# A change to a kernel

A Trainium2 kernel in raw Bass. Each change is traced through the code before it is run; then its result is given, and at the end why.

## The inputs

From the reference program:

~~~python
kernel_name = 'mk_vit_tower_cls_d2_tok_img256_r4_d49b25'
~~~

The reference program's inputs, by name, type and shape:

~~~text
x: float32 [32, 3, 64, 64]
cls_tok: float32 [1, 1, 64]
L0_tok_W: float32 [64, 768]
L0_tok_b: float32 [64]
L0_attn_W_qk: float32 [2, 64, 64]
L0_attn_b_qk: float32 [2, 64]
L0_attn_W_v: float32 [64, 64]
L0_attn_b_v: float32 [64]
L0_attn_gamma: float32 [64]
L0_attn_beta: float32 [64]
L0_ffn_W_fx: float32 [64, 512]
L0_ffn_b_fx: float32 [512]
L0_ffn_W_x: float32 [64, 512]
L0_ffn_b_x: float32 [512]
L0_ffn_W_slice: float32 [64, 64]
L0_ffn_b_slice: float32 [64]
L0_ffn_W_q: float32 [64, 64]
L0_ffn_W_k: float32 [64, 64]
L0_ffn_W_v: float32 [64, 64]
L0_ffn_W_out: float32 [512, 64]
L0_ffn_b_out: float32 [64]
L0_ffn_temperature: float32 [1, 8, 1, 1]
L1_attn_Wq: float32 [64, 64]
L1_attn_Wk: float32 [64, 64]
L1_attn_Wv: float32 [64, 64]
L1_attn_Wo: float32 [64, 64]
L1_ffn_gate_w: float32 [64, 16]
L1_ffn_gate_b: float32 [16]
L1_ffn_w1: float32 [16, 64, 128]
L1_ffn_w2: float32 [16, 64, 128]
L1_ffn_w3: float32 [16, 128, 64]
~~~

## The kernel

This version passes the check below. Parts that the changes do not touch are left out, as marked.

~~~python
from contextlib import ExitStack
import concourse.bass as bass
from concourse import mybir
F32 = mybir.dt.float32
F32R = mybir.dt.float32r
ALU = mybir.AluOpType
ACT = mybir.ActivationFunctionType
AX_X = mybir.AxisListType.X
EPS = 1e-5
def vit_tower_kernel(nc, x, cls_tok, tok_W, tok_b, a0_W_qk, a0_b_qk, a0_W_v, a0_b_v, a0_gamma, a0_beta,
                     f0_W_fx, f0_b_fx, f0_W_x, f0_b_x, f0_W_slice, f0_b_slice, f0_W_q, f0_W_k, f0_W_v,
                     f0_W_out, f0_b_out, f0_temperature, a1_Wq, a1_Wk, a1_Wv, a1_Wo,
                     f1_gate_w, f1_gate_b, f1_w1, f1_w2, f1_w3, out):
    B, C, IMG, _ = x.shape
    D = cls_tok.shape[2]
    PATCH = 16
    HP = IMG // PATCH
    N = HP * HP + 1
    G = 6
    R = G * N
    NT = -(-B // G)
    TP = NT * R
    T = B * N
    H = f0_temperature.shape[1]
    HH = H // 2
    S = f0_W_slice.shape[1]
    E, _, HID = f1_w1.shape
    A = D + 1
    HALF = T // 2
    XC = HALF // N
    FIRST = (512 // R) * R
    IH = 8
    NCH = C * PATCH // IH
    assert D == 64 and S == 64 and B * HP == 128 and R <= 128 and HID == 128 and C == 3
    LOW = 32
    rows = [min(G, B - t * G) * N for t in range(NT)]
    imgs = [min(G, B - t * G) for t in range(NT)]
    pairs = [n // 2 for n in imgs]
    with ExitStack() as ctx:
        def sb(name, shape, dt=F32):
            return ctx.enter_context(nc.sbuf_tensor(name, shape, dt))
        def sem(name):
            return ctx.enter_context(nc.semaphore(name))
        bank = [ctx.enter_context(nc.psum_tensor(f"bank{i}", [128, 512], F32)) for i in range(8)]
        region = sb("region", [128, 2 * G * H * S])
        XIN, PIX = C * PATCH * IMG, 2 * 512
        CH = HP * 128
        xin = region[:, 0:XIN].rearrange("p (c n) -> p c n", c=C)
        pixT = region[:, XIN:XIN + PIX].rearrange("p (k n) -> p k n", k=2)
        tokw = region[0:D, XIN + PIX:XIN + PIX + C * PATCH * PATCH]
# ... lines 51 to 67 left out
        wout = sb("wout", [128, HH, D])
# ... lines 69 to 79 left out
        same = sb("same", [R, R])
        causal = sb("causal", [R, R])
# ... lines 82 to 87 left out
        wfxT = sb("wfxT", [128, HH, 2, D])
        wxT = sb("wxT", [128, HH, 2, D])
# ... lines 90 to 93 left out
        qT = sb("qT", [128, HH, 2, D])
        kT = sb("kT", [128, HH, 2, D])
        gramh, graml = (sb(n, [128, H, 2 * D], F32R) for n in ("gramh", "graml"))
        wvo = sb("wvo", [128, HH, D])
# ... lines 98 to 110 left out
        xT = sb("xT", [A, TP])
        xS = sb("xS", [2 * D, TP], F32R)
# ... lines 113 to 115 left out
        smT = sb("smT", [D, TP])
        q0T = sb("q0T", [D, TP])
        qsT = sb("qsT", [D, TP])
        v0 = sb("v0", [R, NT, D])
# ... lines 120 to 125 left out
        bnc = sb("bnc", [D, 1])
        att = sb("att", [R, NT, R])
# ... lines 128 to 133 left out
        nsum = sb("nsum", [128, 2, HH, G])
        nrec = sb("nrec", [128, 2, HH, G])
        snT = sb("snT", [128, 3, HH, R])
# ... lines 137 to 143 left out
        rT = sb("rT", [128, 2, HH, R])
        pT = sb("pT", [R, 2, H, R])
        vox = sb("vox", [R, 2, H, D])
# ... lines 147 to 162 left out
        with ExitStack() as early:
            t1h, t1l = (early.enter_context(nc.sbuf_tensor(n, [2 * D, H, T], F32R)) for n in ("t1h", "t1l"))
# ... lines 165 to 167 left out
        names = """x_in0 x_in1 x_in2 tokw_in a0_in f0_in l1_in moe_in w12_in small_in fx_in ident const late
            tokwT_ps tokwT_sb re_even re_odd pix_ps pix_even pix_odd tok_ps tok_sb htm_ps h_upd
            wT_ps wT_sb ab_ps ab_sb pick gram_ps gram_hi gram_sb ws_ps ws_sb ws_hi ws_lo rt wvo_ps wvo_sb vo_ps vo_hi vo_sb l1_ps l1_sb l1b_ps l1b_sb
            ln_st ln_mv ln_cen ln_std ln_rstd ln_xn ln_ps ln_xT
            k_ps q_ps v_ps k_max k_sub k_exp k_sum k_rec k_sm q_sb v_sb sm_ps sm_sb vexp_d vexp_p lam_ps bn_st bn_mv bn_std
            bn_rstd bn_a bn_m bn_c q_scaled at_ps at_sb ao_ps
            t1_ps t1_hi t1_lo s_ps s_max s_sub s_exp s_sum s_rec s_w n_sum n_eps n_rec s_n m_ps m_sb z_ps z_sb sn_ps snT_sb
            l_ps u_max u_sub u_exp u_sum u_rec u_w et_ps et_sb r_ps r_sb p_ps p_sb vo_ps2 vo_sb2 o_ps o_sb ot_ps
# ... lines 176 to 187 left out
        def _(sp):
            xv = x.rearrange("b c (hp i) w -> c b hp (i w)", hp=HP)
            sp.dma_start(tokw[:, :], tok_W).then_inc(s["tokw_in"], 16)
            for c in range(C):
                for b0 in range(0, B, B // 4):
                    sp.dma_start(xin[b0 * HP:(b0 + B // 4) * HP, c, :], xv[c, b0:b0 + B // 4]).then_inc(s[f"x_in{c}"], 16)
            for group, loads in (
# ... lines 195 to 198 left out
                               (wv2[:, 0, :], f0_W_v), (wv2[:, 1, :], f0_W_v))),
                    ("a0_in", ((wk_a[0:D, :], a0_W_qk[1]), (wk_a[D:A, :], a0_b_qk[1:2, :]),
                               (wq_a[0:D, :], a0_W_qk[0]), (wq_a[D:A, :], a0_b_qk[0:1, :]),
                               (wv_a[0:D, :], a0_W_v), (wv_a[D:A, :], row(a0_b_v)))),
                    ("f0_in", ((wq2[0:D, :], f0_W_q), (wq2[D:128, :], f0_W_q), (wk2[0:D, :], f0_W_k), (wk2[D:128, :], f0_W_k),
                               (wout[:, :, :], f0_W_out.rearrange("(a p) d -> p a d", p=128)),
                               (wslice[0:D, :], f0_W_slice), (wslice[D:128, :], f0_W_slice),
                               (bslice[0:1, :], row(f0_b_slice)), (bslice[D:D + 1, :], row(f0_b_slice)),
                               (temp[:, :], f0_temperature.rearrange("a h b c -> a (h b c)").to_broadcast([128, H])))),
                    ("l1_in", ((l1q[:, :], a1_Wq), (l1k[:, :], a1_Wk), (l1v[:, :], a1_Wv), (l1o[:, :], a1_Wo),
                               (gate_a[0:D, :], f1_gate_w), (gate_a[D:A, :], row(f1_gate_b)))),
# ... lines 210 to 216 stand in the diff
            sp.wait_ge(s["e_res"], 1)
            ov = out.rearrange("b n d -> (b n) d")
            full = NT - 1
            sp.dma_start(ov[0:full * R, :].rearrange("(t p) d -> p t d", p=R), xn[:, 0:full, :]).then_inc(s["stored"], 16)
            sp.dma_start(ov[full * R:T, :], xn[0:rows[full], full, :]).then_inc(s["stored"], 16)
            sp.wait_ge(s["stored"], 32)
        def reorder(k, engine, copy, done):
            c, ih = divmod(k, PATCH // IH)
            engine.wait_ge(s[f"x_in{c}"], 4 * 16)
            if k >= 2:
                engine.wait_ge(s["pix_ps"], k - 1)
# ... lines 228 to 231 left out
        def _(act):
            def evac(dst, src):
                return nc.scalar.activation(dst, src, ACT.Copy)
# ... lines 235 to 253 left out
            def layernorm(k, while_waiting=lambda: None):
                tables(ACT.Sqrt)
                act.wait_ge(s["ln_mv"], (k + 1) * NT)
                nc.scalar.activation(std[:, :].unsqueeze(2), lmv[:, :, 1:2], ACT.Sqrt, bias=EPSC[0:R, 0:1]).then_inc(s["ln_std"], 1)
# ... lines 258 to 260 left out
                evac(xT[0:D, 0:FIRST], bank[6][0:D, 0:FIRST]).then_inc(s["ln_xT"], 1)
            def twice(ps):
                return ps[:, 0:HH * D].rearrange("p (k d) -> p k d", k=HH).unsqueeze(2).to_broadcast([128, HH, 2, D])
# ... lines 264 to 270 left out
            def folded_second():
# ... lines 272 to 276 left out
                evac(wvo[:, :, :], bank[5][:, 0:HH * D].rearrange("p (k d) -> p k d", k=HH)).then_inc(s["wvo_sb"], 1)
            def folded_third():
                act.wait_ge(s["gram_ps"], 1)
                for i in range(2):
                    evac(gramh[:, i::2, :], bank[i][:, :].rearrange("p (k d) -> p k d", k=HH)).then_inc(s["gram_hi"], 1)
            def folded_fourth():
                act.wait_ge(s["vo_ps"], 1)
                for i in range(2):
                    evac(voh[:, i::2, :], bank[2 + i][:, 0:HH * D].rearrange("p (k d) -> p k d", k=HH)).then_inc(s["vo_hi"], 1)
            layernorm(0, folded_first)
            for i in range(2):
                act.wait_ge(s["q_ps"], i + 1)
                evac(q0T[:, i * HALF:(i + 1) * HALF], bank[2 + i][0:D, 0:HALF]).then_inc(s["q_sb"], 1)
            act.wait_ge(s["v_ps"], 1)
            evac(v0[:, :, :], bank[4][0:R, 0:NT * D].rearrange("p (t d) -> p t d", t=NT)).then_inc(s["v_sb"], 1)
# ... lines 292 to 301 left out
            evac(xS[0:D - 1, 0:FIRST], bank[6][0:D - 1, 0:FIRST]).then_inc(s["x_hi"], 1)
            folded_fourth()
            def product_parts(n):
                i, hd = divmod(n, H)
                act.wait_ge(s["t1_ps"], n + 1)
                evac(t1h[:, hd, i * HALF:(i + 1) * HALF], bank[3 + n % 4][:, 0:HALF]).then_inc(s["t1_hi"], 1)
# ... lines 308 to 317 left out
            def blocks(t):
# ... lines 319 to 322 left out
                for i in range(2):
                    for j in range(2):
                        src, dst = (slice(a * S, (a + 1) * S) for a in (i, j))
                        def view(a):
                            return a.rearrange("p k (q i n) -> p k q i n", q=G // 2, i=2)[:, :, 0:np_, j, :]
                        evac(view(etx[dst, t % 3, i::2, :]),
                             view(bank[3][src, 0:HH * R].rearrange("p (k r) -> p k r", k=HH))).then_inc(s["et_sb"], 1)
            def spread_z(t, p):
                if not (0 <= t < NT and p < pairs[t]):
                    return
                act.wait_ge(s["z_ps"], t + 1)
                if t >= 2:
                    act.wait_ge(s["l_ps"], sum(pairs[0:t - 1]))
                for i in (2 * p, 2 * p + 1):
                    nc.scalar.activation(zx[0:rows[t], t % 2, i, :], bank[7][0:rows[t], :], ACT.Copy,
                                         scale=imgmask[0:rows[t], i:i + 1]).then_inc(s["z_sb"], 1)
# ... lines 339 to 343 left out
            def values(t):
                act.wait_ge(s["vo_ps2"], t + 1)
                if t >= 2:
                    act.wait_ge(s["o_ps"], t - 1)
                evac(vox[0:rows[t], t % 2], bank[0][0:rows[t], :].rearrange("p (h d) -> p h d", h=H)).then_inc(s["vo_sb2"], 1)
            def slice_attention_exp(t, p):
                if 0 <= t < NT and p < pairs[t]:
                    u = sum(pairs[0:t]) + p
                    act.wait_ge(s["u_sub"], u + 1)
                    if t >= 2:
                        act.wait_ge(s["r_ps"], t - 1)
                    nc.scalar.activation(fe[:, t % 2, p], lg[:, u % 2], ACT.Exp).then_inc(s["u_exp"], 1)
# ... lines 356 to 362 stand in the diff
                act.wait_ge(s["o_ps"], t + 1)
                nc.scalar.activation(hT0[:, t * R:t * R + rows[t]], bank[4][0:D, 0:rows[t]], ACT.Identity,
                                     bias=bout[:, 0:1]).then_inc(s["o_sb"], 1)
# ... lines 366 to 381 stand in the diff
                slice_attention_exp(i - 2, 2)
                spread_z(i - 1, 2)
                if i < NT:
                    blocks(i)
                if i >= 3:
                    o_out(i - 3)
            layernorm(2)
            for i in range(2):
                act.wait_ge(s["t_ps"], i + 1)
                evac(qsT[:, i * HALF:(i + 1) * HALF], bank[i][0:D, 0:HALF]).then_inc(s["t_sb"], 1)
            act.wait_ge(s["v_ps"], 2)
            evac(vt1[:, :, :], bank[4][0:R, 0:NT * D].rearrange("p (t d) -> p t d", t=NT)).then_inc(s["v_sb"], 1)
            layernorm(3)
            evac(xS[0:D, 0:FIRST], bank[6][0:D, 0:FIRST]).then_inc(s["x_hi"], 1)
# ... lines 396 to 415 left out
        def _(pool):
# ... lines 417 to 423 left out
            def select(t, pattern, base, mult, op, value, what="const"):
                link(nc.gpsimd.affine_select(out=t, in_=t, pattern=pattern, base=base, channel_multiplier=mult,
# ... lines 426 to 437 left out
            fill(xT[D:A, :], 1.0)
            for pad in (hT0, smT, q0T, qsT):
# ... lines 440 to 443 left out
            same3 = same[:, :].rearrange("p (i n) -> p i n", i=G)
            fill(same[:, :], 1.0)
# ... lines 446 to 449 left out
            causal3 = causal[:, :].rearrange("p (i n) -> p i n", i=G)
# ... lines 451 to 457 left out
            for t in range(0, NT, 2):
# ... lines 459 to 461 left out
                nc.gpsimd.tensor_tensor(vexp[:, 0], v0[:, t:t + 1, :].to_broadcast([R, G, D]),
                                        imgmask[:, :].unsqueeze(2).to_broadcast([R, G, D]), ALU.mult).then_inc(s["vexp_p"], 1)
            def weights(t):
                pool.wait_ge(s["s_rec"], t + 1)
                if t >= 2:
                    pool.wait_ge(s["et_ps"], t - 1)
                rt = rows[t]
                nc.gpsimd.tensor_tensor(sw[0:rt, t % 2], sexp[0:rt, t % 2],
                                        srec[0:rt, t, :].unsqueeze(2).to_broadcast([rt, H, S]), ALU.mult).then_inc(s["s_w"], 1)
            def scaled(t):
                for p in range(pairs[t]):
                    pool.wait_ge(s["u_rec"], sum(pairs[0:t]) + p + 1)
                    nc.gpsimd.tensor_tensor(fe[:, t % 2, p], fe[:, t % 2, p],
                                            urec[:, t % 2, p, :].unsqueeze(2).to_broadcast([128, H, S]), ALU.mult).then_inc(s["u_w"], 1)
            for i in range(NT + 2):
                if i < NT:
# ... lines 478 to 484 stand in the diff
            for j, (wi, hi, lo) in enumerate(((w1, w1h, w1l), (w2, w2h, w2l))):
                pool.wait_ge(s["w_hi"], j + 1)
                nc.gpsimd.tensor_tensor(lo[:, :, :], wi[:, :, :], hi[:, :, :].bitcast(F32), ALU.subtract).then_inc(s["w_lo"], 1)
        @block.vector
        def _(dve):
            def cp(dst, src):
                return nc.vector.tensor_copy(dst, src)
            dve.wait_ge(s["const"], CONSTS)
            dve.wait_ge(s["ident"], 2)
            nc.vector.tensor_tensor(pick[:, :], ident[0:LOW + E, 0:E], ident[0:LOW + E, LOW:LOW + E], ALU.add).then_inc(s["pick"], 1)
            nc.vector.tensor_copy(dispT[0:LOW, :], ident[0:LOW, LOW:LOW + 1].to_broadcast([LOW, TP])).then_inc(s["d_zero"], 1)
            nc.vector.tensor_copy(xS[D // 2:D, :], ONE[D // 2:D, 0:1].to_broadcast([D // 2, TP])).then_inc(s["x_pad"], 1)
            nc.vector.tensor_copy(xS[D + D // 2:2 * D, :], ident[D + D // 2:2 * D, 0:1].to_broadcast([D // 2, TP])).then_inc(s["x_pad"], 1)
# ... lines 498 to 504 left out
            cp(hT0[:, 0:T].rearrange("p (b n) -> p b n", n=N)[:, :, 0:1],
               cls[:, 0:1].unsqueeze(1).to_broadcast([D, B, 1])).then_inc(s["tok_sb"], 1)
            dve.wait_ge(s["htm_ps"], 1)
            cp(h[:, :, :], bank[3][0:R, 0:NT * D].rearrange("p (t d) -> p t d", t=NT)).then_inc(s["h_upd"], 1)
            def layernorm(k, while_waiting=lambda: None):
# ... lines 510 to 516 left out
                nc.vector.tensor_tensor(xc[:, :, :], h[:, :, :], lmv[:, :, 0:1].to_broadcast([R, NT, D]),
# ... lines 518 to 522 left out
                nc.vector.tensor_tensor(xn[:, :, :], xc[:, :, :], rstd[:, :].unsqueeze(2).to_broadcast([R, NT, D]),
                                        ALU.mult).then_inc(s["ln_xn"], 1)
                while_waiting()
                dve.wait_ge(s["ln_ps"], k + 1)
                cp(xT[0:D, FIRST:TP], bank[7][0:D, 0:TP - FIRST]).then_inc(s["ln_xT"], 1)
            layernorm(0)
            for i in range(2):
# ... lines 530 to 533 left out
                nc.vector.tensor_tensor(kexp[:, i * HALF:(i + 1) * HALF].rearrange("p (b n) -> p b n", n=N),
                                        bank[i][0:D, 0:HALF].rearrange("p (b n) -> p b n", n=N),
                                        kmax[:, i * XC:(i + 1) * XC].unsqueeze(2).to_broadcast([D, XC, N]),
# ... lines 537 to 543 left out
            nc.vector.tensor_tensor(smT[:, 0:T].rearrange("p (b n) -> p b n", n=N), kv,
                                    krec[:, :].unsqueeze(2).to_broadcast([D, B, N]), ALU.mult).then_inc(s["k_sm"], 1)
            for t in range(NT + 1):
                if t < NT and t % 2:
# ... lines 548 to 550 left out
                    nc.vector.tensor_tensor(vexp[:, 1], v0[:, t:t + 1, :].to_broadcast([R, G, D]),
                                            imgmask[:, :].unsqueeze(2).to_broadcast([R, G, D]), ALU.mult).then_inc(s["vexp_d"], 1)
# ... lines 553 to 560 left out
            nc.vector.tensor_tensor(bna[:, :], gamma[:, :], bnr[:, :], ALU.mult).then_inc(s["bn_a"], 1)
            dve.wait_ge(s["bn_a"], 1)
            nc.vector.tensor_tensor(bnm[:, :], mv[:, 0:1], bna[:, :], ALU.mult).then_inc(s["bn_m"], 1)
            dve.wait_ge(s["bn_m"], 1)
            nc.vector.tensor_tensor(bnc[:, :], beta[:, :], bnm[:, :], ALU.subtract).then_inc(s["bn_c"], 1)
            dve.wait_ge(s["q_sb"], 2)
            nc.vector.tensor_scalar(qsT[:, 0:T], q0T[:, 0:T], bna[:, 0:1], None, ALU.mult).then_inc(s["q_scaled"], 1)
            def split_tokens(j, feats):
                dve.wait_ge(s["ln_ps"], 2 * j + 2)
                cp(xS[0:feats, FIRST:TP], bank[7][0:feats, 0:TP - FIRST]).then_inc(s["x_hi_last"], 1)
                dve.wait_ge(s["x_hi_last"], j + 1)
                nc.vector.tensor_tensor(xS[D:D + feats, FIRST:TP], bank[7][0:feats, 0:TP - FIRST],
                                        xS[0:feats, FIRST:TP].bitcast(F32), ALU.subtract).then_inc(s["x_lo"], 1)
# ... lines 574 to 589 stand in the diff
                                        ALU.add).then_inc(s["h_upd"], 1)
            dve.wait_ge(s["f0_in"], 10 * 16)
            nc.vector.tensor_scalar(rtemp[:, :], temp[:, :], 0.1, 5.0, ALU.max, ALU.min).then_inc(s["rt"], 1)
            dve.wait_ge(s["rt"], 1)
            nc.vector.reciprocal(rtemp[:, :], rtemp[:, :]).then_inc(s["rt"], 1)
            dve.wait_ge(s["rt"], 2)
            dve.wait_ge(s["ws_ps"], 1)
# ... lines 597 to 603 stand in the diff
            nc.vector.tensor_tensor(wsl[:, :, :], ws[:, :, :], wsh[:, :, :].bitcast(F32), ALU.subtract).then_inc(s["ws_lo"], 1)
            def folded_low():
                for i in range(2):
                    dve.wait_ge(s["gram_hi"], i + 1)
                    nc.vector.tensor_tensor(graml[:, i::2, :], bank[i][:, :].rearrange("p (k d) -> p k d", k=HH),
                                            gramh[:, i::2, :].bitcast(F32), ALU.subtract).then_inc(s["gram_sb"], 1)
            def values_low():
                for i in range(2):
                    dve.wait_ge(s["vo_hi"], i + 1)
                    nc.vector.tensor_tensor(vol[:, i::2, :], bank[2 + i][:, 0:HH * D].rearrange("p (k d) -> p k d", k=HH),
                                            voh[:, i::2, :].bitcast(F32), ALU.subtract).then_inc(s["vo_sb"], 1)
            dve.wait_ge(s["ao_ps"], 1)
# ... lines 616 to 619 left out
            def product_parts(n):
                i, hd = divmod(n, H)
                dve.wait_ge(s["t1_hi"], n + 1)
                nc.vector.tensor_tensor(t1l[:, hd, i * HALF:(i + 1) * HALF], bank[3 + n % 4][:, 0:HALF],
                                        t1h[:, hd, i * HALF:(i + 1) * HALF].bitcast(F32), ALU.subtract).then_inc(s["t1_lo"], 1)
            def slice_softmax(t):
                rt = rows[t]
                ps = bank[0][0:rt, :].rearrange("p (h g) -> p h g", h=H)
                dve.wait_ge(s["s_ps"], t + 1)
                nc.vector.tensor_reduce(smax[0:rt, t, :], ps, AX_X, ALU.max).then_inc(s["s_max"], 1)
# ... lines 630 to 632 left out
                nc.vector.tensor_tensor(sexp[0:rt, t % 2], ps, smax[0:rt, t, :].unsqueeze(2).to_broadcast([rt, H, S]),
                                        ALU.subtract).then_inc(s["s_sub"], 1)
            def slice_sum(t):
                rt = rows[t]
                dve.wait_ge(s["s_exp"], t + 1)
                nc.vector.tensor_reduce(ssum[0:rt, t, :], sexp[0:rt, t % 2], AX_X, ALU.add).then_inc(s["s_sum"], 1)
                dve.wait_ge(s["s_sum"], t + 1)
                nc.vector.reciprocal(srec[0:rt, t, :], ssum[0:rt, t, :]).then_inc(s["s_rec"], 1)
            def norms(t):
                rt, im = rows[t], imgs[t]
                ps = bank[3][:, 0:HH * R].rearrange("p (k i n) -> p k i n", k=HH, i=G)[:, :, 0:im, :]
                dve.wait_ge(s["et_ps"], t + 1)
                nc.vector.tensor_reduce(nsum[:, t % 2, :, 0:im], ps, AX_X, ALU.add).then_inc(s["n_sum"], 1)
                dve.wait_ge(s["n_sum"], t + 1)
                nc.vector.tensor_scalar(nsum[:, t % 2, :, 0:im], nsum[:, t % 2, :, 0:im], EPS, None, ALU.add).then_inc(s["n_eps"], 1)
                dve.wait_ge(s["n_eps"], t + 1)
# ... lines 649 to 663 stand in the diff
                        same[0:rt, 0:rt].unsqueeze(1).to_broadcast([rt, HH, rt]), ALU.mult).then_inc(sb_sem, 1)
            def slice_attention_softmax(t, p):
                if 0 <= t < NT and p < pairs[t]:
                    u = sum(pairs[0:t]) + p
                    ps = bank[5 + u % 2][:, :].rearrange("p (h g) -> p h g", h=H)
                    dve.wait_ge(s["l_ps"], u + 1)
                    nc.vector.tensor_reduce(umax[:, t, p, :], ps, AX_X, ALU.max).then_inc(s["u_max"], 1)
                    dve.wait_ge(s["u_max"], u + 1)
                    if u >= 2:
                        dve.wait_ge(s["u_exp"], u - 1)
                    nc.vector.tensor_tensor(lg[:, u % 2], ps, umax[:, t, p, :].unsqueeze(2).to_broadcast([128, H, S]),
                                            ALU.subtract).then_inc(s["u_sub"], 1)
            def slice_attention_sum(t, p):
                if 0 <= t < NT and p < pairs[t]:
                    u = sum(pairs[0:t]) + p
                    dve.wait_ge(s["u_exp"], u + 1)
                    nc.vector.tensor_reduce(usum[:, t % 2, p, :], fe[:, t % 2, p], AX_X, ALU.add).then_inc(s["u_sum"], 1)
                    dve.wait_ge(s["u_sum"], u + 1)
                    nc.vector.reciprocal(urec[:, t % 2, p, :], usum[:, t % 2, p, :]).then_inc(s["u_rec"], 1)
            for i in range(NT + 3):
                if i < NT:
                    slice_softmax(i)
                if i == 0:
                    product_parts(0)
                    product_parts(1)
                slice_attention_softmax(i - 2, 0)
                if i < NT:
                    slice_sum(i)
                if i == 0:
                    for n in range(2, 2 * H):
                        product_parts(n)
                slice_attention_softmax(i - 2, 1)
                slice_attention_sum(i - 2, 0)
# ... lines 697 to 706 stand in the diff
                    mask_pairs(s["m_ps"], mm, (slice(0, HH), slice(HH, H)), s["m_sb"], i, s["z_ps"])
            dve.wait_ge(s["ot_ps"], 1)
# ... lines 709 to 715 stand in the diff
            split_tokens(1, D)
            steps = [0]
            def step(ins):
                steps[0] += 1
                ins.then_inc(s["g_step"], 1)
                dve.wait_ge(s["g_step"], steps[0])
            gps = bank[3][0:R, 0:NT * E].rearrange("p (t e) -> p t e", t=NT)
            def over(a):
                return a[:, :].unsqueeze(2).to_broadcast([R, NT, E])
            ranks = rev[:, :].unsqueeze(1).to_broadcast([R, NT, E])
            dve.wait_ge(s["g_ps"], 1)
# ... lines 727 to 729 left out
            step(nc.vector.scalar_tensor_tensor(out=gc[:, :, :], in0=gd[:, :, :], scalar=0.0, in1=ranks, op0=ALU.is_ge, op1=ALU.mult))
            step(nc.vector.tensor_reduce(gr[:, :], gc[:, :, :], AX_X, ALU.max))
            step(nc.vector.tensor_tensor(gs1[:, :, :], gc[:, :, :], over(gr), ALU.is_equal))
            step(nc.vector.scalar_tensor_tensor(out=gd2[:, :, :], in0=gs1[:, :, :], scalar=-1e30, in1=gd[:, :, :], op0=ALU.mult, op1=ALU.add))
            step(nc.vector.tensor_reduce(gr[:, :], gd2[:, :, :], AX_X, ALU.max))
            step(nc.vector.tensor_tensor(gs2[:, :, :], gd2[:, :, :], over(gr), ALU.is_equal))
            step(nc.vector.tensor_tensor(gc[:, :, :], gs2[:, :, :], ranks, ALU.mult))
# ... lines 737 to 740 left out
            step(nc.vector.tensor_tensor(gw[:, :, :], gs2[:, :, :], ge[:, :, :], ALU.mult))
            step(nc.vector.tensor_reduce(gr[:, :], gw[:, :, :], AX_X, ALU.add))
            step(nc.vector.reciprocal(gr[:, :], gr[:, :]))
            nc.vector.tensor_tensor(gw[:, :, :], gw[:, :, :], over(gr), ALU.mult).then_inc(s["g_disp"], 1)
            def hidden(n):
                dve.wait_ge(s["e_silu"], n + 1)
                dve.wait_ge(s["e2_ps"], n + 1)
                nc.vector.tensor_tensor(hid[:, n % RING, :], silu[:, n % RING, :], bank[2 + n % 2][:, 0:HALF], ALU.mult).then_inc(s["e_hid"], 1)
            def weighted(n):
# ... lines 750 to 753 left out
                nc.vector.tensor_tensor(hidw[:, n % RING, :], hid[:, n % RING, :], bank[4 + n % 2][:, 0:HALF], ALU.mult).then_inc(s["e_w"], 1)
# ... lines 755 to 767 left out
        def _(pe):
            def mm_(o, l, r, start=True, stop=True):
                return nc.tensor.matmul(o, l, r, start=start, stop=stop)
# ... lines 771 to 777 left out
            heads = [(hd // 2, slice((hd % 2) * D, (hd % 2 + 1) * D)) for hd in range(H)]
            def once(w):
                return w.rearrange("p a d -> p (a d)")
            def fold_first():
                pe.wait_ge(s["fx_in"], 6 * 16)
                pe.wait_ge(s["const"], CONSTS)
                for b_, w in ((0, wfx_a), (1, wx_a)):
                    for k in range(HH):
                        last = mm_(bank[b_][:, k * D:(k + 1) * D], w[:, k * 128:(k + 1) * 128], fold[:, :])
                    last.then_inc(s["wT_ps"], 1)
                tr(bank[2][:, 0:D], wv2[:, :, :].rearrange("p a d -> p (a d)"), D).then_inc(s["wT_ps"], 1)
            def fold_second():
                pe.wait_ge(s["f0_in"], 10 * 16)
                for b_, w in ((6, wq2), (7, wk2)):
                    for k, half in heads:
                        last = mm_(bank[b_][half, k * D:(k + 1) * D], w[half, :], wfxT[half, k, 0, :])
                    last.then_inc(s["ab_ps"], 1)
                for k, half in heads:
                    last = mm_(bank[5][half, k * D:(k + 1) * D], wvT[half, :], wout[half, k, :])
                last.then_inc(s["wvo_ps"], 1)
            def fold_logits():
                pe.wait_ge(s["ab_sb"], 2)
                for i in range(2):
                    half = slice(i * D, (i + 1) * D)
                    mm_(bank[6 + i][:, 0:HH * S], pickb[i * D:i * D + 1, :],
                        bslice[i * D:i * D + 1, :].unsqueeze(1).to_broadcast([1, HH, S]), True, False)
                    for k in range(HH):
                        last = mm_(bank[6 + i][:, k * S:(k + 1) * S], once(wxT[half, k, :, :]), wslice[half, :], False, k == HH - 1)
                last.then_inc(s["ws_ps"], 1)
            def fold_grams():
                for hd, (k, half) in enumerate(heads):
                    last = mm_(bank[hd % 2][:, k * 2 * D:(k + 1) * 2 * D], once(kT[half, k, :, :]), once(qT[half, k, :, :]))
                last.then_inc(s["gram_ps"], 1)
            def fold_values():
                pe.wait_ge(s["wvo_sb"], 1)
                for hd, (k, half) in enumerate(heads):
                    last = mm_(bank[2 + hd % 2][:, k * D:(k + 1) * D], once(wfxT[half, k, :, :]), wvo[half, k, :])
                last.then_inc(s["vo_ps"], 1)
            def fold_layer1():
                pe.wait_ge(s["l1_in"], 6 * 16)
                mm_(bank[4][0:D, 0:D], l1q[:, :], l1k[:, :])
                tr(bank[4][0:D, D:2 * D], l1o[:, :], D).then_inc(s["l1_ps"], 1)
                pe.wait_ge(s["l1_sb"], 2)
                mm_(bank[5][0:D, 0:D], l1v[:, :], l1oT[:, :]).then_inc(s["l1b_ps"], 1)
# ... lines 822 to 824 left out
            for k in range(NCH + 1):
# ... lines 826 to 832 left out
                if k >= 1:
                    pe.wait_ge(pixels(k - 1), (k - 1) // 2 + 1)
                    mm_(bank[2][0:D, :], tokwT[:, k - 1, :], pixT[:, (k - 1) % 2, :], k == 1, k == NCH).then_inc(s["tok_ps"], 1)
# ... lines 836 to 839 left out
            def layernorm(k):
                pe.wait_ge(s["ln_xn"], k + 1)
                for t in range(NT):
                    b_, c0 = (6, t * R) if t < NT - 1 else (7, 0)
                    last = tr(bank[b_][0:D, c0:c0 + R], xn[:, t, :], R)
# ... lines 845 to 850 left out
            for i in range(2):
                mm_(bank[i][0:D, 0:HALF], wk_a[:, :], xT[:, i * HALF:(i + 1) * HALF]).then_inc(s["k_ps"], 1)
            for t in range(NT):
                last = mm_(bank[4][0:R, t * D:(t + 1) * D], xT[:, t * R:(t + 1) * R], wv_a[:, :])
            last.then_inc(s["v_ps"], 1)
            for i in range(2):
                mm_(bank[2 + i][0:D, 0:HALF], wq_a[:, :], xT[:, i * HALF:(i + 1) * HALF]).then_inc(s["q_ps"], 1)
# ... lines 858 to 860 left out
            for t in range(NT):
                last = tr(bank[5][0:R, t * D:(t + 1) * D], smT[:, t * R:(t + 1) * R], D)
            last.then_inc(s["sm_ps"], 1)
            pe.wait_ge(s["sm_sb"], 1)
            pe.wait_ge(s["q_sb"], 2)
            for t in range(NT):
                if t % 2:
                    pe.wait_ge(s["vexp_d"], t // 2 + 1)
                else:
                    pe.wait_ge(s["vexp_p"], t // 2 + 1)
                if t >= 4:
                    pe.wait_ge(s["bn_st"], t - 3)
                mm_(bank[t % 4][0:D, 0:imgs[t] * D], sm[:, t, :],
                    vexp[:, t % 2, 0:imgs[t], :]).then_inc(s["lam_ps"], 1)
# ... lines 875 to 891 stand in the diff
            layernorm(1)
            fold_values()
            pe.wait_ge(s["h_upd"], 2)
            fold_layer1()
            def flat(w):
                return w[:, :, :].rearrange("p h d -> p (h d)")
            def token_product_operands():
                for n in range(2 * H):
                    i, hd = divmod(n, H)
                    if n >= 4:
                        pe.wait_ge(s["t1_lo"], n - 3)
                    cols = slice(i * HALF, (i + 1) * HALF)
                    mm_(bank[3 + n % 4][:, 0:HALF], gramh[:, hd, :], xS[:, cols], True, False)
                    mm_(bank[3 + n % 4][:, 0:HALF], graml[:, hd, :], xS[:, cols], False, True).then_inc(s["t1_ps"], 1)
# ... lines 906 to 910 left out
            def slots(t):
                return slice(t * R, t * R + rows[t])
            def slice_logits(t):
# ... lines 914 to 917 left out
                mm_(bank[0][0:rows[t], :], xS[:, slots(t)], flat(wsh), True, False)
                mm_(bank[0][0:rows[t], :], xS[:, slots(t)], flat(wsl), False, True).then_inc(s["s_ps"], 1)
            def weights_T(t):
                rt = rows[t]
# ... lines 922 to 924 left out
                elif t >= 1:
                    pe.wait_ge(s["et_sb"], 4 * t)
                for k in range(HH):
                    last = tr(bank[3][:, k * R:k * R + rt], sw[0:rt, t % 2, 2 * k:2 * k + 2, :].rearrange("p h g -> p (h g)"), rt)
                last.then_inc(s["et_ps"], 1)
            def token_products(t):
                rt = rows[t]
                if t >= 3:
                    pe.wait_ge(s["p_sb"], 2 * (t - 2))
                elif t >= 1:
                    pe.wait_ge(s["m_sb"], 2 * t)
# ... lines 936 to 943 stand in the diff
                pe.wait_ge(s["m_sb"], 2 * (t + 1))
                if t >= 1:
                    pe.wait_ge(s["z_sb"], sum(imgs[0:t]))
                for hd in range(H):
                    last = mm_(bank[7][0:rt, hd * S:(hd + 1) * S], mm[0:rt, t % 2, hd, 0:rt], sn[0:rt, t % 2, hd, :])
                last.then_inc(s["z_ps"], 1)
            def slices(t):
                rt = rows[t]
                pe.wait_ge(s["snT_sb"], t + 1)
                if t >= 3:
                    pe.wait_ge(s["o_sb"], t - 2)
                elif t >= 1:
                    pe.wait_ge(s["s_n"], t)
                for k in range(HH):
                    last = tr(bank[4][0:rt, k * 2 * S:(k + 1) * 2 * S], snT[:, t % 3, k, 0:rt], 128)
                last.then_inc(s["sn_ps"], 1)
            def logits(t, p):
                if 0 <= t < NT and p < pairs[t]:
                    rt = rows[t]
                    pe.wait_ge(s["z_sb"], sum(imgs[0:t]) + 2 * p + 2)
                    u = sum(pairs[0:t]) + p
                    if u >= 2:
                        pe.wait_ge(s["u_sub"], u - 1)
                    for hd in range(H):
                        for j in range(2):
                            last = mm_(bank[5 + u % 2][j * S:(j + 1) * S, hd * S:(hd + 1) * S],
                                       zx[0:rt, t % 2, 2 * p + j, hd * S:(hd + 1) * S], sn[0:rt, t % 2, hd, :])
                    last.then_inc(s["l_ps"], 1)
            def project_values(t):
# ... lines 973 to 978 left out
                mm_(bank[0][0:rows[t], :], xS[:, slots(t)], flat(voh), True, False)
                mm_(bank[0][0:rows[t], :], xS[:, slots(t)], flat(vol), False, True).then_inc(s["vo_ps2"], 1)
            def r(t):
                pe.wait_ge(s["u_w"], sum(pairs[0:t + 1]))
                pe.wait_ge(s["et_sb"], 4 * min(t + 3, NT))
                for p in range(pairs[t]):
                    for hd, (k, half) in enumerate(heads):
                        c0 = k * R + p * 2 * N
                        last = mm_(bank[3][half, c0:c0 + 2 * N], fe[:, t % 2, p, hd, :], etx[:, t % 3, hd, p * 2 * N:(p + 1) * 2 * N])
                last.then_inc(s["r_ps"], 1)
            def products_back(t):
# ... lines 990 to 1006 stand in the diff
                    slice_logits(i)
                if i == 0:
                    token_product_operands()
# ... lines 1010 to 1020 stand in the diff
                logits(i - 2, 2)
                if i < 3:
                    token_products(i)
                if i < NT:
                    weights_T(i)
                if i >= 3:
                    output(i - 3)
                if 3 <= i < NT:
                    token_products(i)
            pe.wait_ge(s["o_sb"], NT)
            for t in range(NT):
                last = tr(bank[5][0:R, t * D:(t + 1) * D], hT0[:, t * R:(t + 1) * R], D)
            last.then_inc(s["ot_ps"], 1)
            layernorm(2)
            for i in range(2):
                mm_(bank[i][0:D, 0:HALF], g1[:, :], xT[0:D, i * HALF:(i + 1) * HALF]).then_inc(s["t_ps"], 1)
            for t in range(NT):
# ... lines 1038 to 1046 stand in the diff
            for t in range(NT):
                last = mm_(bank[3][0:R, t * E:(t + 1) * E], xT[:, t * R:(t + 1) * R], gate_a[:, :])
            last.then_inc(s["g_ps"], 1)
            pe.wait_ge(s["w_lo"], 2)
            pe.wait_ge(s["x_lo"], 4)
            def columns(n):
                return slice(n % 2 * HALF, (n % 2 + 1) * HALF)
            def up(n):
                if n >= 2:
                    pe.wait_ge(s["e_silu"], n - 1)
                    pe.wait_ge(s["e_hid"], n - 1)
                for b_, hi, lo, done in ((n % 2, w1h, w1l, "e1_ps"), (2 + n % 2, w2h, w2l, "e2_ps")):
                    mm_(bank[b_][:, 0:HALF], hi[:, n // 2, :], xS[:, columns(n)], True, False)
                    mm_(bank[b_][:, 0:HALF], lo[:, n // 2, :], xS[:, columns(n)], False, True).then_inc(s[done], 1)
            def dispatch(n):
# ... lines 1062 to 1064 left out
                mm_(bank[4 + n % 2][:, 0:HALF], pick[:, e:e + 1].to_broadcast([LOW + E, HID]), dispT[:, columns(n)]).then_inc(s["db_ps"], 1)
            def down(n):
                e, i = divmod(n, 2)
                pe.wait_ge(s["e_w"], n + 1)
                mm_(bank[6 + i][0:D, 0:HALF], w3[:, e, :], hidw[:, n % RING, :], e == 0, e == E - 1).then_inc(s["e_out"], 1)
# ... lines 1070 to 1073 left out
            for t in range(NT):
                b_, c0 = (4, t * R) if t < NT - 1 else (5, 0)
                last = tr(bank[b_][0:E, c0:c0 + R], gw[:, t, :], R)
# ... lines 1077 to 1097 left out
def kernel(**inputs):
# ... lines 1099 to 1108 left out
    for i, (shape, dtype) in enumerate(_OUTS):
# ... lines 1110 to 1115 left out
~~~

## The check

Each version is built for the chip and then run in the instruction-level simulator with its race detector on. The run must end, and the outputs must be finite and agree with the reference within bounds. A version can fail by a data race, a semaphore race, a deadlock, NaN or inf, wrong values, a read of memory that it has not written, or a refusal by the build. The simulator fills memory that was never written with NaN and refuses most reads of bytes that still belong to an earlier tile. The race detector takes semaphore waits and drains, with what follows from them, as order. Queue order serves between TensorE's matmuls and transposes, except in the row-tile case below; on another engine it does not order a compute instruction's write after an earlier compute instruction's read, whatever the distance. It also counts as data races, when nothing orders them, two engines on one PSUM bank and 32-partition quadrant, reads included; two matmuls from different row tiles of one tiling mode into one bank and quadrant; and two Pool instructions in which different Q7 cores both read or both write the same 16 partitions, the cores being counted from each operand's start partition. A wait on an engine's compute instruction covers its earlier compute instructions. Most reads of SBUF or PSUM bytes last written under another tensor's name are refused, padding included.

## Change 1, to the kernel above

~~~diff
--- before.py
+++ after.py
@@ -210,7 +210,7 @@
                     ("moe_in", ((w3[:, :, :], f1_w3.rearrange("e f d -> f e d")),))):
                 for dst, src in loads:
                     sp.dma_start(dst, src).then_inc(s[group], 16)
-            sp.wait_ge(s["m_ps"], NT)
+            sp.wait_ge(s["m_ps"], 2 * NT)
             for half in (slice(0, D), slice(D, 2 * D)):
                 sp.dma_start(w1[half, :, :], f1_w1.rearrange("e d f -> d e f")).then_inc(s["w12_in"], 16)
                 sp.dma_start(w2[half, :, :], f1_w2.rearrange("e d f -> d e f")).then_inc(s["w12_in"], 16)
@@ -356,7 +356,7 @@
             def r_out(t):
                 act.wait_ge(s["r_ps"], t + 1)
                 if t >= 2:
-                    act.wait_ge(s["p_ps"], t - 1)
+                    act.wait_ge(s["p_ps"], 2 * (t - 1))
                 evac(rT[:, t % 2, :, 0:rows[t]],
                      bank[3][:, 0:HH * R].rearrange("p (k r) -> p k r", k=HH)[:, :, 0:rows[t]]).then_inc(s["r_sb"], 1)
             def o_out(t):
@@ -366,16 +366,22 @@
             for i in range(NT + 3):
                 if 0 <= i - 1 < NT:
                     slices(i - 1)
+                if i == 0:
+                    product_parts(0)
+                    product_parts(1)
                 if i < NT:
                     slice_exp(i)
                 if i == 0:
-                    for n in range(2 * H):
+                    for n in range(2, 2 * H):
                         product_parts(n)
                 slice_attention_exp(i - 2, 0)
-                spread_z(i - 1, 0)
-                if i >= 3:
+                if i < 3:
+                    spread_z(i - 1, 0)
+                else:
                     r_out(i - 3)
                 slice_attention_exp(i - 2, 1)
+                if i >= 3:
+                    spread_z(i - 1, 0)
                 spread_z(i - 1, 1)
                 if i >= 3:
                     values(i - 3)
@@ -478,7 +484,7 @@
                     weights(i)
                 if i >= 2:
                     scaled(i - 2)
-            pool.wait_ge(s["m_ps"], NT)
+            pool.wait_ge(s["m_ps"], 2 * NT)
             pool.wait_ge(s["w12_in"], 4 * 16)
             for wi, hi in ((w1, w1h), (w2, w2h)):
                 nc.gpsimd.tensor_copy(hi[:, :, :], wi[:, :, :]).then_inc(s["w_hi"], 1)
@@ -574,16 +580,15 @@
                 dve.wait_ge(s["x_hi"], j + 1)
                 nc.vector.tensor_tensor(xS[D:D + feats, 0:FIRST], bank[6][0:feats, 0:FIRST],
                                         xS[0:feats, 0:FIRST].bitcast(F32), ALU.subtract).then_inc(s["x_lo"], 1)
-            def mask_attention(k, op_scalar):
-                dve.wait_ge(s["at_ps"], k + 1)
-                for b_, t0, t1_ in ((0, 0, NT - 1), (1, NT - 1, NT)):
-                    src = bank[b_][0:R, 0:(t1_ - t0) * R].rearrange("p (t r) -> p t r", r=R)
-                    m = (same if k == 0 else causal)[:, :].unsqueeze(1).to_broadcast([R, t1_ - t0, R])
+            def mask_attention(k):
+                for t in range(NT):
+                    dve.wait_ge(s["at_ps"], k * NT + t + 1)
+                    b_, c0 = (0, t * R) if t < NT - 1 else (1, 0)
                     if k == 0:
-                        i_ = nc.vector.tensor_tensor(att[:, t0:t1_, :], src, m, ALU.mult)
+                        i_ = nc.vector.tensor_tensor(att[:, t, :], bank[b_][0:R, c0:c0 + R], same[:, :], ALU.mult)
                     else:
-                        i_ = nc.vector.scalar_tensor_tensor(out=att[:, t0:t1_, :], in0=src, scalar=0.0, in1=m,
-                                                            op0=ALU.max, op1=ALU.mult)
+                        i_ = nc.vector.scalar_tensor_tensor(out=att[:, t, :], in0=bank[b_][0:R, c0:c0 + R], scalar=0.0,
+                                                            in1=causal[:, :], op0=ALU.max, op1=ALU.mult)
                     i_.then_inc(s["at_sb"], 1)
             def residual(k, ps):
                 nc.vector.tensor_tensor(h[:, :, :], h[:, :, :], ps[0:R, 0:NT * D].rearrange("p (t d) -> p t d", t=NT),
@@ -597,7 +602,7 @@
             for i in range(2):
                 nc.vector.tensor_tensor(ws[:, i::2, :], bank[6 + i][:, 0:HH * S].rearrange("p (k g) -> p k g", k=HH),
                                         rtemp[:, i::2].unsqueeze(2).to_broadcast([128, HH, S]), ALU.mult).then_inc(s["ws_sb"], 1)
-            mask_attention(0, None)
+            mask_attention(0)
             dve.wait_ge(s["ws_sb"], 2)
             cp(wsh[:, :, :], ws[:, :, :]).then_inc(s["ws_hi"], 1)
             dve.wait_ge(s["ws_hi"], 1)
@@ -649,15 +654,15 @@
                 nc.vector.reciprocal(nrec[:, t % 2, :, 0:im], nsum[:, t % 2, :, 0:im]).then_inc(s["n_rec"], 1)
                 dve.wait_ge(s["n_rec"], t + 1)
                 if t >= 3:
-                    dve.wait_ge(s["p_ps"], t - 2)
+                    dve.wait_ge(s["p_ps"], 2 * (t - 2))
                 nc.vector.tensor_tensor(snT[:, t % 3, :, 0:rt].rearrange("p k (i n) -> p k i n", n=N), ps,
                                         nrec[:, t % 2, :, 0:im].unsqueeze(3).to_broadcast([128, HH, im, N]), ALU.mult).then_inc(s["snT_sb"], 1)
             def mask_pairs(ps_sem, dst, heads_of, sb_sem, t, used):
                 rt = rows[t]
-                dve.wait_ge(ps_sem, t + 1)
                 if t >= 2:
                     dve.wait_ge(used, t - 1)
                 for i in range(2):
+                    dve.wait_ge(ps_sem, 2 * t + i + 1)
                     nc.vector.tensor_tensor(
                         dst[0:rt, t % 2, heads_of[i], 0:rt],
                         bank[1 + i][0:rt, 0:HH * R].rearrange("p (k r) -> p k r", k=HH)[:, :, 0:rt],
@@ -697,10 +702,11 @@
                 if i >= 3:
                     mask_pairs(s["p_ps"], pT, (slice(0, H, 2), slice(1, H, 2)), s["p_sb"], i - 3, s["o_ps"])
                 slice_attention_softmax(i - 2, 2)
-                slice_attention_sum(i - 2, 1)
                 if i < 3:
                     mask_pairs(s["m_ps"], mm, (slice(0, HH), slice(HH, H)), s["m_sb"], i, s["z_ps"])
-                if i < NT:
+                    norms(i)
+                slice_attention_sum(i - 2, 1)
+                if 3 <= i < NT:
                     norms(i)
                 slice_attention_sum(i - 2, 2)
                 if 3 <= i < NT:
@@ -709,7 +715,7 @@
             residual(1, bank[5])
             layernorm(2)
             dve.wait_ge(s["late"], LATE)
-            mask_attention(1, None)
+            mask_attention(1)
             dve.wait_ge(s["ao_ps"], 2)
             residual(2, bank[5])
             layernorm(3)
@@ -875,17 +881,16 @@
             fold_logits()
             pe.wait_ge(s["bn_st"], NT)
             pe.wait_ge(s["q_scaled"], 1)
-            def attention(left, right, k):
+            def attention(left, right):
                 for t in range(NT):
                     b_, c0 = (0, t * R) if t < NT - 1 else (1, 0)
-                    last = mm_(bank[b_][0:R, c0:c0 + R], left[0:D, t * R:(t + 1) * R], right[0:D, t * R:(t + 1) * R])
-                last.then_inc(s["at_ps"], 1)
-                pe.wait_ge(s["at_sb"], 2 * (k + 1))
-            attention(smT, qsT, 0)
+                    mm_(bank[b_][0:R, c0:c0 + R], left[0:D, t * R:(t + 1) * R], right[0:D, t * R:(t + 1) * R]).then_inc(s["at_ps"], 1)
+            attention(smT, qsT)
             for t in range(NT):
-                mm_(bank[5][0:R, t * D:(t + 1) * D], att[:, t, :], v0[:, t, :], True, False)
-                last = mm_(bank[5][0:R, t * D:(t + 1) * D], q0T[:, t * R:(t + 1) * R],
-                           bnc[:, 0:1].to_broadcast([D, D]), False, True)
+                mm_(bank[5][0:R, t * D:(t + 1) * D], q0T[:, t * R:(t + 1) * R], bnc[:, 0:1].to_broadcast([D, D]), t == 0, False)
+            for t in range(NT):
+                pe.wait_ge(s["at_sb"], t + 1)
+                last = mm_(bank[5][0:R, t * D:(t + 1) * D], att[:, t, :], v0[:, t, :], False, t == NT - 1)
             last.then_inc(s["ao_ps"], 1)
             fold_grams()
             pe.wait_ge(s["ws_sb"], 2)
@@ -936,8 +941,7 @@
                 for i in range(2):
                     o = bank[1 + i][0:rt, 0:HH * R].rearrange("p (k r) -> p k r", k=HH)[:, :, 0:rt]
                     mm_(o, xS[:, slots(t)], t1h[:, i * HH:(i + 1) * HH, slots(t)], True, False)
-                    last = mm_(o, xS[:, slots(t)], t1l[:, i * HH:(i + 1) * HH, slots(t)], False, True)
-                last.then_inc(s["m_ps"], 1)
+                    mm_(o, xS[:, slots(t)], t1l[:, i * HH:(i + 1) * HH, slots(t)], False, True).then_inc(s["m_ps"], 1)
             def z(t):
                 rt = rows[t]
                 pe.wait_ge(s["s_n"], t + 1)
@@ -990,17 +994,18 @@
                 rt = rows[t]
                 pe.wait_ge(s["r_sb"], t + 1)
                 pe.wait_ge(s["m_sb"], 2 * min(t + 3, NT))
-                for hd, (k, half) in enumerate(heads):
-                    c0 = k * R
-                    last = mm_(bank[1 + hd % 2][0:rt, c0:c0 + rt], snT[half, t % 3, k, 0:rt], rT[half, t % 2, k, 0:rt])
-                last.then_inc(s["p_ps"], 1)
+                for i in range(2):
+                    for k, half in heads[i::2]:
+                        last = mm_(bank[1 + i][0:rt, k * R:k * R + rt], snT[half, t % 3, k, 0:rt], rT[half, t % 2, k, 0:rt])
+                    last.then_inc(s["p_ps"], 1)
             def output(t):
                 rt = rows[t]
-                pe.wait_ge(s["p_sb"], 2 * (t + 1))
                 pe.wait_ge(s["vo_sb2"], t + 1)
                 pe.wait_ge(s["s_n"], min(t + 3, NT))
-                for hd in range(H):
-                    last = mm_(bank[4][0:D, 0:rt], vox[0:rt, t % 2, hd, :], pT[0:rt, t % 2, hd, 0:rt], hd == 0, hd == H - 1)
+                for i in range(2):
+                    pe.wait_ge(s["p_sb"], 2 * t + i + 1)
+                    for hd in range(i, H, 2):
+                        last = mm_(bank[4][0:D, 0:rt], vox[0:rt, t % 2, hd, :], pT[0:rt, t % 2, hd, 0:rt], hd == 0, hd == H - 1)
                 last.then_inc(s["o_ps"], 1)
             for i in range(NT + 3):
                 if i < NT:
@@ -1010,11 +1015,15 @@
                 logits(i - 2, 0)
                 if 0 <= i - 1 < NT:
                     slices(i - 1)
-                if 0 <= i - 1 < NT:
-                    z(i - 1)
-                if i >= 3:
+                if i < 3:
+                    if 0 <= i - 1 < NT:
+                        z(i - 1)
+                    logits(i - 2, 1)
+                else:
+                    logits(i - 2, 1)
                     r(i - 3)
-                logits(i - 2, 1)
+                    if i - 1 < NT:
+                        z(i - 1)
                 if i >= 3:
                     products_back(i - 3)
                     project_values(i - 3)
@@ -1038,9 +1047,10 @@
                 last = mm_(bank[4][0:R, t * D:(t + 1) * D], xT[0:D, t * R:(t + 1) * R], vo1[:, :])
             last.then_inc(s["v_ps"], 1)
             pe.wait_ge(s["t_sb"], 2)
-            attention(xT, qsT, 1)
+            attention(xT, qsT)
             pe.wait_ge(s["v_sb"], 2)
             for t in range(NT):
+                pe.wait_ge(s["at_sb"], NT + t + 1)
                 last = mm_(bank[5][0:R, t * D:(t + 1) * D], att[:, t, :], vt1[:, t, :])
             last.then_inc(s["ao_ps"], 1)
             layernorm(3)
~~~

### Trace

1. Hunks in the diff's order.
- SP waits `m_ps` at `2 * NT` before loading w1 and w2.
- ACT `r_out` waits `p_ps` at `2 * (t - 1)`.
- ACT main loop: `product_parts(0)` and `(1)` precede `slice_exp(0)`; `spread_z(i - 1, 0)` and `r_out` swap around `slice_attention_exp`.
- Pool waits `m_ps` at `2 * NT`.
- DVE `mask_attention` goes from two wide reads to NT reads of banks 0 and 1, one per `at_ps` count; `att` is written tile by tile and `at_sb` counts NT per call.
- DVE `norms` and `mask_pairs` use doubled `p_ps` and `m_ps` counts; `norms(i)` moves ahead of `slice_attention_sum(i - 2, 1)` for i < 3.
- PE `attention` increments `at_ps` on every matmul and drops its closing `at_sb` wait.
- PE bank 5 sum is reordered: bias products first, then `att` products, each behind `at_sb`.
- PE `token_products` and `products_back` work and signal per half, and `output` works per half.
- PE main loop: `logits(i - 2, 1)`, `r` and `z` are reordered; layer 1 attention uses the new `at_sb` counts.

2. Sizes. `R <= 128` with G = 6 needs N <= 21, and N = HP*HP + 1, so HP <= 4. `B * HP == 128` then gives B = 32 if HP = 4, hence N = 17, R = 102, NT = 6, T = 544, HALF = 272, FIRST = 510. A smaller HP would give a larger B and no fewer tiles. The tiles have 6, 6, 6, 6, 6 and 2 images, and pairs are 3, 3, 3, 3, 3, 1.

3. `m_ps` counts. `token_products(t)` now adds 2 per tile, so 12 in all. SP and Pool wait for `2 * NT` = 12, which is every product. `mask_pairs` waits `2 * t + i + 1`: 1 and 2 at t = 0, 7 and 8 at t = 3, 11 and 12 at t = 5. Half i = 0 lies in bank 1 and half i = 1 in bank 2. Does DVE reading bank 1 meet PE writing bank 2? Those are different banks, so there is no collision, and the increment sits on the second matmul of the half. The count closes.

4. `p_ps` counts. `products_back` adds 2 per tile. `r_out` at t = 2 wants 2, meaning tile 0 is done and rT slot 0 is free; at t = 5 it wants 8, tile 3. `norms` at t = 3 wants 2, tile 0, for snT slot 0. `heads[i::2]` sends even heads to bank 1 and odd heads to bank 2, as `hd % 2` did. `output` waits `p_sb` at `2 * t + i + 1` and reads pT heads i, i+2 and so on, which is what DVE half i wrote. Its start flag falls on hd = 0 and its stop flag on hd = H - 1, the last of the odd half. This matches.

5. Can the reordered main loops block one another? For i = 3: PE issues `logits(1, 0)`, `slices(2)`, `logits(1, 1)`, `r(0)`, `z(2)`. `logits(1, 1)` has u = 4 and wants `u_sub` 3, which is tile 0's work. It also wants `z_sb` 6 + 4 = 10, given by ACT at i = 2. `r(0)` wants `u_w` 3 and `et_sb` 12, from `scaled(0)` and `blocks(2)` of earlier trips. ACT runs `slice_attention_exp(1, 0)`, then `r_out(0)`, which needs `r(0)`, then exp (1, 1), then `spread_z(2, 0)` after `z(2)`. `r(0)` does not need exp (1, 1). No cycle shows. At i = 8, `i - 1 < NT` is false, so no extra `z` is issued.

6. Is early `norms(i)` for i < 3 able to starve PE? It needs `et_ps` i + 1 from `weights_T(i)`, which follows `logits(i - 2, 2)`. At i = 2 that logits call has u = 2 and needs `u_sub` 1, from `slice_attention_softmax(0, 0)`, already earlier in DVE's list. `weights_T(2)` needs `s_w` 3; Pool issues `weights(2)` before `scaled(0)`. That order runs.

7. ACT `product_parts(0)` and `(1)` need only `t1_ps` 1 and 2. PE issues `slice_logits(0)` first and then these products. DVE waits `t1_hi` 1 and 2 after `slice_softmax(0)`. No wait points back.

8. Bank 5 accumulation. Start is set only at t == 0 of the bias products. By the Trainium skill's PSUM page, that clears the written bits over the whole bank on the quadrants written, here all four for 102 partitions. Tiles 1 to 5 then overwrite where bits are clear, and the `att` products add. Columns are disjoint, 6 * 64 = 384. This gives the right sum. `bnc` was written before `q_scaled`, which PE waits for.

9. Does the dropped `at_sb` wait leave anything open? For k = 0 the loop waits `at_sb` 1 to 6 before `fold_grams` reuses banks 0 and 1. For k = 1 it waits 7 to 12. Every `att` tile is waited before being read, so SBUF is covered.

10. Banks 0 and 1 during `attention`. PE: `b_, c0 = (0, t * R) if t < NT - 1 else (1, 0)`, then a matmul with `.then_inc(s["at_ps"], 1)`, with no wait in the loop. Tiles 0 to 4 all land in bank 0, columns 0:102, 102:204, and so on to 408:510, partitions 0 to 101. DVE: `dve.wait_ge(s["at_ps"], k * NT + t + 1)`, at t = 0, k = 0 a wait for 1, then a read of `bank[b_][0:R, c0:c0 + R]` in bank 0, columns 0:102, same partitions. That wait covers matmul 0 only. What orders DVE's read of tile 0 against PE's matmul 1 into bank 0?

11. Search for an order. PE's next `at_sb` wait comes after all six attention matmuls and the bias products, so matmul 1 does not follow the read. DVE's wait for 1 does not cover matmul 1, so the read does not follow the matmul. DVE's preceding `ws_ps` wait covers only `fold_logits`, which PE issues before `attention`. Disjoint columns do not help: the same PSUM page says collisions go by bank and 32-partition quadrant, not address, and the check counts such a pair as a race. Only tile 5, in bank 1, and tile 4, the last in bank 0, are clear. Before the change the single increment after the last matmul kept every read behind every write. At k = 1 the same pairs recur with counts 7 to 10.

12. Weighing. Counts, accumulation and loop order hold as far as printed lines go. The pairing of DVE's read of tile t with PE's matmul t + 1 in bank 0 has no ordering edge for t = 0 to 3, on any schedule, and comes early in the run. A data race on the PSUM bank is the expected first failure.

Verdict before the run: it fails with a data race (chance of passing: 4 in 100).

### Result

The version failed with a data race.

~~~text
PsumBankConflict: PSUM bank conflict (core 0): DVE READ(bank0) and the earlier PE WRITE(bank0) both use PSUM bank 0, partitions 0-31, and nothing orders them: the earlier instruction is PE instruction #118 and engine DVE is only synchronized with PE instructions through #114.
Prior Instruction I-1735 :  PE Matmult out=[dt.float32@bank0_set+408:[[512, 102], [1, 102]]] in=[dt.float32@qsT_set+408:[[612, 64], [1, 102]], dt.float32@smT_set+408:[[612, 64], [1, 102]]] start_tensor_calc=True stop_tensor_calc=True tile_size=(64, 128) tile_position=(0, 0)  update:S[at_ps]++1
Current Instruction I-845 : DVE TensorTensor wait:S[at_ps]>=1 out=[dt.float32@att_set:[[612, 102], [1, 102]]] in=[dt.float32@bank0_set:[[512, 102], [1, 102]], dt.float32@same_set:[[102, 102], [1, 102]]] op=AluOpType.mult  update:S[at_sb]++1
~~~

## Trying a fix

Steps 10 and 11 found this. DVE I-845 waits only `at_ps` >= 1 and reads bank 0; PE instruction #118, I-1735, is tile 4's matmul (offset 408), while DVE is synchronized with PE only through #114, tile 0's. Each bank 0 read must wait for the call's fifth increment.

~~~diff
--- before.py
+++ after.py
@@ -583,5 +583,5 @@
             def mask_attention(k):
                 for t in range(NT):
-                    dve.wait_ge(s["at_ps"], k * NT + t + 1)
+                    dve.wait_ge(s["at_ps"], k * NT + max(t + 1, NT - 1))
                     b_, c0 = (0, t * R) if t < NT - 1 else (1, 0)
                     if k == 0:
~~~

With NT = 6 the bank 0 reads wait for 5 and then 11, which cover all five matmuls into that bank; tile 5 still waits for 6 and 12. PE waits for no `at_sb` inside `attention`, so no cycle arises, and the uncounted sixth increment follows the counted ones on PE. The `at_sb` counts and the reads by tile stay. The remaining risk is a fault hidden so far in the reordered loops, whose neighbours are partly left out; success is likely. Chance of passing: 87 in 100.

The patched version passed the check.

The pass confirms that the order was missing and that the reordered loops and the bank 5 sum hold in the simulator; the patched version was not run on a chip. The patch cures the fault: the bank 0 reads wait for the last write there. It gives up overlap of those reads with tiles 1 to 4, not with tile 5 or the bias products. Spreading the tiles of `attention` over more banks would be another place to mend, provided that those banks are free then and that each bank's reads still come after its last matmul.

## Why change 1 failed

The deciding rule, bank × quadrant rather than address, is in the check and on the Trainium skill's PSUM page.

A chip would meet this fault where the accesses overlap: that page measures a TensorE write against a VectorE read, disjoint columns included, as raising `PSUM_COLLISION`, and colliding readers mostly get wrong data. This kernel on a chip: not run.

The trace in hindsight. Step 11 decided it, resting on step 10: waiting for count 1 covers matmul 0 only, and nothing ties the read to the later writes of bank 0.

Step 6's claim that `weights_T(2)` needs `s_w` 3 rests on left-out lines.

To carry over. When one increment after several matmuls into a PSUM bank is split into one per matmul, check whether the reader freed by each count touches a bank and quadrant that later matmuls still write without waiting for that read, whatever the columns.
